# First version of a two-layer gated block in raw Bass: on-chip routing plans, expert matmuls with gathered rows, and a shared FFN with combine, all ordered by hand-written semaphores

A Trainium2 kernel in raw Bass, reviewed for correctness before it was run.

## The reference

~~~python
import numpy as np
import jax
import jax.numpy as jnp
def _softmax(x, axis=-1):
    return jax.nn.softmax(x, axis=axis)
def _gelu(x):
    return jax.nn.gelu(x, approximate=True)
def _silu(x):
    return jax.nn.silu(x)
def _sigmoid(x):
    return jax.nn.sigmoid(x)
def _layernorm(x, axis=-1, eps=1e-05):
    m = jnp.mean(x, axis=axis, keepdims=True)
    v = jnp.var(x, axis=axis, keepdims=True)
    return (x - m) / jnp.sqrt(v + eps)
def _scatter_add(tgt, idx, src, axis=0):
    return tgt.at[idx].add(src)
def _segment_sum(src, seg, n):
    return jax.ops.segment_sum(src, seg, n)
kernel_name = 'mk_flamingo_gated_d1_seqx_r4_a14778'
def setup_inputs(seed: int=0):
    np.random.seed(seed)
    _w = jnp.asarray
    def _rec_inputs():
        import jax
        import jax.numpy as jnp
        _rk = jax.random.key(seed)
        x = -0.000125 + 0.9999 * jax.random.normal(jax.random.fold_in(_rk, 1), (4, 512, 512), jnp.float32)
        _lenS = 512 - jax.random.randint(jax.random.fold_in(_rk, 7), (4,), 0, max(1, 512 // 4) + 1, jnp.int32)
        _lenS2 = 512 - jax.random.randint(jax.random.fold_in(_rk, 8), (4,), 0, max(1, 512 // 4) + 1, jnp.int32)
        itok_BxS_13_99985 = jax.random.randint(jax.random.fold_in(_rk, 11), (4, 512), 13, 99986, jnp.int32)
        _ctx_2048P = jax.random.normal(jax.random.fold_in(_rk, 12), (4, 16, 512), jnp.float32)
        _ctx_2048c = jax.random.dirichlet(jax.random.fold_in(_rk, 512), 0.3 * jnp.ones((16,), jnp.float32), (4, 512))
        _ctx_2048t = jnp.einsum('bsk,bkd->bsd', _ctx_2048c, _ctx_2048P)
        _ctx_2048t = _ctx_2048t * jax.lax.rsqrt(jnp.mean(jnp.square(_ctx_2048t)) + 1e-12) * 0.953939
        ctx_2048 = 6.82029e-06 + 0.0200006 * (_ctx_2048t + 0.3 * jax.random.normal(jax.random.fold_in(_rk, 612), (4, 512, 512), jnp.float32))
        _g = jax.random.normal(jax.random.fold_in(_rk, 9001), (2, 1), jnp.float32)
        _g = jnp.sign(_g) * jnp.maximum(jnp.abs(_g), 1.0) + (_g == 0) * 1.0
        g_xattn = _g[0]
        g_ffn = _g[1]
        return (x, itok_BxS_13_99985, ctx_2048, g_xattn, g_ffn)
    x, itok_BxS_13_99985, ctx_2048, g_xattn, g_ffn = _rec_inputs()
    def _L0_xattn_setup():
        import jax, jax.numpy as jnp
        import numpy as np
        B, S, D = (4, 1024, 512)
        E = 4
        F = 2048 // E
        VOCAB = 25000
        key = jax.random.key(seed)
        k1, k2, k3, k4, k5 = jax.random.split(key, 5)
        hidden_states = jax.random.normal(k1, (B, S, D), dtype=jnp.float32)
        token_ids = jax.random.randint(k2, (B, S), 0, VOCAB, dtype=jnp.int64)
        Wg = jax.random.normal(k3, (E, F, D), dtype=jnp.float32) * 0.02
        Wu = jax.random.normal(k4, (E, F, D), dtype=jnp.float32) * 0.02
        Wd = jax.random.normal(k5, (E, D, F), dtype=jnp.float32) * 0.02
        return {'hidden_states': hidden_states, 'token_ids': token_ids, 'Wg': Wg, 'Wu': Wu, 'Wd': Wd}
    _L0_xattn_all = _L0_xattn_setup()
    _L0_xattn_in = {k: v for k, v in _L0_xattn_all.items() if k in ()}
    del _L0_xattn_all
    def _L0_ffn_setup():
        import jax, jax.numpy as jnp
        import numpy as np
        H = 512
        E = 16
        I = 128
        IS = 512
        TOP_K = 2
        B, S = (1, 512)
        key = jax.random.key(seed)
        ks = jax.random.split(key, 9)
        std = 0.02
        return {'hidden_states': jax.random.normal(ks[0], (B, S, H), dtype=jnp.float32), 'gate_w': jax.random.normal(ks[1], (E, H), dtype=jnp.float32) * std, 'w1': jax.random.normal(ks[2], (E, I, H), dtype=jnp.float32) * std, 'w2': jax.random.normal(ks[3], (E, H, I), dtype=jnp.float32) * std, 'w3': jax.random.normal(ks[4], (E, I, H), dtype=jnp.float32) * std, 'ws_gate': jax.random.normal(ks[5], (IS, H), dtype=jnp.float32) * std, 'ws_up': jax.random.normal(ks[6], (IS, H), dtype=jnp.float32) * std, 'ws_down': jax.random.normal(ks[7], (H, IS), dtype=jnp.float32) * std, 'shared_gate_w': jax.random.normal(ks[8], (1, H), dtype=jnp.float32) * std}
    _L0_ffn_all = _L0_ffn_setup()
    _L0_ffn_in = {k: v for k, v in _L0_ffn_all.items() if k in ('gate_w', 'w1', 'w2', 'w3', 'ws_gate', 'ws_up', 'ws_down', 'shared_gate_w')}
    del _L0_ffn_all
    return {'x': x, 'itok_BxS_13_99985': itok_BxS_13_99985, 'ctx_2048': ctx_2048, 'g_xattn': g_xattn, 'g_ffn': g_ffn, 'L0_ffn_gate_w': _L0_ffn_in['gate_w'], 'L0_ffn_w1': _L0_ffn_in['w1'], 'L0_ffn_w2': _L0_ffn_in['w2'], 'L0_ffn_w3': _L0_ffn_in['w3'], 'L0_ffn_ws_gate': _L0_ffn_in['ws_gate'], 'L0_ffn_ws_up': _L0_ffn_in['ws_up'], 'L0_ffn_ws_down': _L0_ffn_in['ws_down'], 'L0_ffn_shared_gate_w': _L0_ffn_in['shared_gate_w']}
def reference(x, itok_BxS_13_99985, ctx_2048, g_xattn, g_ffn, L0_ffn_gate_w, L0_ffn_w1, L0_ffn_w2, L0_ffn_w3, L0_ffn_ws_gate, L0_ffn_ws_up, L0_ffn_ws_down, L0_ffn_shared_gate_w):
    import jax
    import jax.numpy as jnp
    def _L0_xattn_ref(hidden_states, token_ids, Wg, Wu, Wd):
        import jax, jax.numpy as jnp
        import numpy as np
        B, S, D = (4, 1024, 512)
        E = 4
        F = 2048 // E
        VOCAB = 25000
        tokens_per_expert = VOCAB // E
        tid = jnp.clip(token_ids, 0, VOCAB - 1)
        expert_ids = jnp.minimum(tid // tokens_per_expert, E - 1)
        out = jnp.zeros_like(hidden_states)
        for e in range(E):
            g = jax.nn.silu(jnp.einsum('bsd,fd->bsf', hidden_states, Wg[e]))
            u = jnp.einsum('bsd,fd->bsf', hidden_states, Wu[e])
            y = jnp.einsum('bsf,df->bsd', g * u, Wd[e])
            out = jnp.where((expert_ids == e)[..., None], y, out)
        return out
    def _L0_ffn_ref(hidden_states, gate_w, w1, w2, w3, ws_gate, ws_up, ws_down, shared_gate_w):
        import jax, jax.numpy as jnp
        import numpy as np
        H = 512
        E = 16
        I = 128
        IS = 512
        TOP_K = 2
        B, S = (1, 512)
        b, s, h = hidden_states.shape
        x = hidden_states.reshape(-1, h)
        T = x.shape[0]
        router_logits = x @ gate_w.T
        routing = jax.nn.softmax(router_logits.astype(jnp.float32), axis=-1)
        topw, sel = jax.lax.top_k(routing, TOP_K)
        topw = topw / jnp.sum(topw, axis=-1, keepdims=True)
        topw = topw.astype(x.dtype)
        combine = jnp.zeros((T, E), dtype=x.dtype).at[jnp.arange(T)[:, None], sel].set(topw)
        hmid = jax.nn.silu(jnp.einsum('th,eih->tei', x, w1)) * jnp.einsum('th,eih->tei', x, w3)
        hmid = hmid * combine[:, :, None]
        moe_out = jnp.einsum('tei,ehi->th', hmid, w2)
        shared = jax.nn.silu(x @ ws_gate.T) * (x @ ws_up.T) @ ws_down.T
        shared = jax.nn.sigmoid(x @ shared_gate_w.T) * shared
        return (moe_out + shared).reshape(b, s, h)
    x = x + jnp.tanh(g_xattn[0]) * _L0_xattn_ref(_layernorm(x, axis=-1), itok_BxS_13_99985, ctx_2048, ctx_2048, ctx_2048)
    x = x + jnp.tanh(g_ffn[0]) * _L0_ffn_ref(_layernorm(x, axis=-1), L0_ffn_gate_w, L0_ffn_w1, L0_ffn_w2, L0_ffn_w3, L0_ffn_ws_gate, L0_ffn_ws_up, L0_ffn_ws_down, L0_ffn_shared_gate_w)
    return x
_drawn_inputs = setup_inputs
def setup_inputs(seed=0):
    import zlib
    import numpy as np
    out = dict(_drawn_inputs(seed))
    spreads = {}
    factors = {'L0_ffn_gate_w': 3.642,
     'L0_ffn_w1': 3.464,
     'L0_ffn_w2': 3.4,
     'L0_ffn_w3': 3.407,
     'L0_ffn_shared_gate_w': 8.0}
    for name, (base, spread) in spreads.items():
        noise = np.random.default_rng([zlib.crc32(name.encode()), seed]).standard_normal(out[name].shape)
        drawn = base * np.exp(spread * noise) if base else spread * noise
        out[name] = jnp.asarray(drawn.astype(out[name].dtype))
    for name, factor in factors.items():
        out[name] = (out[name] * factor).astype(out[name].dtype)
    return out
~~~

## The kernel

A first version; none has passed the check yet.

The kernel computes the token-id-routed expert layer and then the top-2 MoE with a shared expert, both behind layernorms and tanh gates. Tokens are sorted into 128-row expert tiles by a plan built with scans and one-hot matmuls. Rows are gathered and scattered by indirect DMA, and each phase runs as a software pipeline. Semaphores start at a credit so that prologue, loop and epilogue can share one wait formula. During the MoE phase the sync queue already prefetches the first two tiles of the shared expert.

~~~python
from contextlib import ExitStack
import numpy as np
import concourse.bass as bass
from concourse import mybir
ALU = mybir.AluOpType
ACT = mybir.ActivationFunctionType
AX_X = mybir.AxisListType.X
F32 = mybir.dt.float32
I32 = mybir.dt.int32
U32 = mybir.dt.uint32
P = 128
TOKENS, D, KD = 2048, 512, 4
COLS = TOKENS // P
XE, VOCAB = 4, 25000
E, INNER = 16, 128
TOPK = 2
XT = TOKENS // P + XE - 1
MT = TOPK * TOKENS // P + E - 1
LG = E + 1
ROW = 576
EPS = 1e-5
CREDIT = 2
C_ID, C_TRI, C_ONE, C_IOTA, C_STEP, C_RANK, C_TOK, C_PAD, C_END = np.cumsum(
    [0, P, P, P, P, 16, 16, COLS, XT]).tolist()
def constants():
    t = np.zeros((P, C_END), np.float32)
    p = np.arange(P)
    t[:, C_ID:C_ID + P] = np.eye(P)
    t[:, C_TRI:C_TRI + P] = p[:, None] < p[None, :]
    t[:, C_ONE:C_ONE + P] = 1.0
    t[:, C_IOTA:C_IOTA + P] = p[None, :]
    t[:, C_STEP:C_STEP + 16] = P * np.arange(16)[None, :]
    t[:, C_RANK:C_RANK + 16] = 16 - np.arange(16)[None, :]
    t[:, C_TOK:C_TOK + COLS] = p[:, None] * COLS + np.arange(COLS)[None, :] + 1
    t[:, C_PAD:C_PAD + XT] = TOKENS + 1 + P * np.arange(XT)[None, :] + p[:, None]
    return t
def build(nc, x, ids, ctx_t, gates, w13_t, w2_t, gu_t, dn_t, rt_t, consts, out):
    with ExitStack() as stack:
        def sb(name, shape, dt=F32):
            return stack.enter_context(nc.sbuf_tensor(name, shape, dt))
        def sem(name):
            return stack.enter_context(nc.semaphore(name))
        x1_rows = nc.dram_tensor("x1_rows", [TOKENS + XT * P, ROW], F32).ap()
        z_rows = nc.dram_tensor("z_rows", [TOKENS + XT * P, D], F32).ap()
        y_rows = nc.dram_tensor("y_rows", [MT * P, D], F32).ap()
        ctx_w = sb("ctx_w", [P, XE * KD * D])
        w13 = sb("w13", [P, E * KD * 2 * INNER])
        w2 = sb("w2", [P, E * D])
        gu_w = sb("gu_w", [P, KD, 2 * D])
        dn_w = sb("dn_w", [P, KD, D])
        rt_w = sb("rt_w", [P, KD, LG])
        cst = sb("cst", [P, C_END])
        gate_in = sb("gate_in", [P, 2])
        gate = sb("gate", [P, 2])
        nhalf = sb("nhalf", [P, 1])
        ids_i = sb("ids_i", [P, COLS], I32)
        ids_f = sb("ids_f", [P, COLS])
        xin = [sb(f"xin{b}", [P, D]) for b in range(4)]
        xn = [sb(f"xn{b}", [P, D]) for b in range(2)]
        xT = [sb(f"xT{b}", [P, D]) for b in range(2)]
        sg = [sb(f"sg{b}", [P, D]) for b in range(2)]
        hT = [sb(f"hT{b}", [P, D]) for b in range(2)]
        x1l = [sb(f"x1l{b}", [P, ROW]) for b in range(2)]
        z = [sb(f"z{b}", [P, D]) for b in range(2)]
        zT = [sb(f"zT{b}", [P, D]) for b in range(2)]
        bn1 = [sb(f"bn1_{b}", [P, 6]) for b in range(2)]
        bn2 = [sb(f"bn2_{b}", [P, 6]) for b in range(2)]
        mv1 = [sb(f"mv1_{b}", [P, 2]) for b in range(2)]
        mv2 = [sb(f"mv2_{b}", [P, 2]) for b in range(2)]
        ve1 = [sb(f"ve1_{b}", [P, 1]) for b in range(2)]
        ve2 = [sb(f"ve2_{b}", [P, 1]) for b in range(2)]
        rs1 = [sb(f"rs1_{b}", [P, 1]) for b in range(2)]
        rs2 = [sb(f"rs2_{b}", [P, 1]) for b in range(2)]
        load_idx = [sb(f"load_idx{b}", [P, 1], U32) for b in range(4)]
        store_idx = [sb(f"store_idx{b}", [P, 1], U32) for b in range(4)]
        y_idx = [sb(f"y_idx{b}", [P, 2], U32) for b in range(2)]
        x_take = sb("x_take", [P, XT], U32)
        x_put = sb("x_put", [P, XT], U32)
        x_exp = sb("x_exp", [P, XT], I32)
        m_take = sb("m_take", [P, MT], U32)
        m_exp = sb("m_exp", [P, MT], I32)
        m_slot = sb("m_slot", [P, TOPK, COLS], U32)
        logits = sb("logits", [P, COLS, LG])
        scales = sb("scales", [P, 3, COLS])
        bank = [stack.enter_context(nc.psum_tensor(f"bank{b}", [P, 512], F32)) for b in range(8)]
        ident = cst[:, C_ID:C_ID + P]
        s_small, s_ctx, s_rt = sem("s_small"), sem("s_ctx"), sem("s_rt")
        s_w13, s_w2, s_sh = sem("s_w13"), sem("s_w2"), sem("s_sh")
        s_lg_in = sem("s_lg_in")
        waited = {nc.vector: sem("dve_waited"), nc.gpsimd: sem("pool_waited")}
        s_gate, s_exp, s_zero = sem("s_gate"), sem("s_exp"), sem("s_zero")
        x_bn1, x_ag1, x_bn2, x_ag2 = (sem(n) for n in ("x_bn1", "x_ag1", "x_bn2", "x_ag2"))
        dve_chain = sem("dve_chain")
        plan_tot, plan_cnt = sem("plan_tot"), sem("plan_cnt")
        plan_hot, plan_inv, plan_ready = sem("plan_hot"), sem("plan_inv"), sem("plan_ready")
        take_idx, put_idx = sem("take_idx"), sem("put_idx")
        x_loaded = [sem(f"x_loaded{b}") for b in range(4)]
        z_stored = [sem(f"z_stored{b}") for b in range(2)]
        x1_stored = [sem(f"x1_stored{b}") for b in range(2)]
        stats1, rstd1, xn_ready = sem("stats1"), sem("rstd1"), sem("xn_ready")
        xT_turned, xT_ready = sem("xT_turned"), sem("xT_ready")
        g_done, g_silu, h_ready = sem("g_done"), sem("g_silu"), sem("h_ready")
        hT_turned, hT_ready = sem("hT_turned"), sem("hT_ready")
        y_done, x1_ready = sem("y_done"), sem("x1_ready")
        stats2, rstd2, z_ready = sem("stats2"), sem("rstd2"), sem("z_ready")
        zT_turned, zT_ready = sem("zT_turned"), sem("zT_ready")
        lg_done, lg_ready = sem("lg_done"), sem("lg_ready")
        m_loaded = [sem(f"m_loaded{b}") for b in range(2)]
        m_stored = [sem(f"m_stored{b}") for b in range(2)]
        m_turned, m_zT = sem("m_turned"), sem("m_zT")
        m_gu, m_silu, m_h = sem("m_gu"), sem("m_silu"), sem("m_h")
        m_hturned, m_hT = sem("m_hturned"), sem("m_hT")
        m_y, m_yout = sem("m_y"), sem("m_yout")
        s_zin = [sem(f"s_zin{b}") for b in range(2)]
        s_x1in = [sem(f"s_x1in{b}") for b in range(2)]
        s_yin = [sem(f"s_yin{b}") for b in range(2)]
        s_out = [sem(f"s_out{b}") for b in range(2)]
        s_turned, s_zT = sem("s_turned"), sem("s_zT")
        s_gu, s_silu, s_h = sem("s_gu"), sem("s_silu"), sem("s_h")
        s_hturned, s_hT = sem("s_hturned"), sem("s_hT")
        s_y, s_r1, s_r2, s_r = sem("s_y"), sem("s_r1"), sem("s_r2"), sem("s_r")
        def wait(eng, semaphore, value):
            if not (isinstance(value, int) and value <= 0):
                eng.wait_ge(semaphore, value)
        def wait_alone(eng, semaphore, value):
            eng.wait_ge(semaphore, value)
            eng.sem_inc(waited[eng], 1)
        def done(t):
            return t + 1 + CREDIT
        def dma_done(n):
            return 16 * (n + 2)
        def swdma_done(n):
            return 16 * (n + 1)
        def dma_start_value(eng, sems):
            for s in sems:
                eng.sem_inc(s, 16)
        def start_value(eng, sems):
            for s in sems:
                eng.sem_inc(s, CREDIT)
        def plan_views(region, experts, choices, tiles):
            at, views = 0, {}
            for name, n in (("hot", choices * COLS * P), ("where", choices * COLS * tiles),
                            ("scan", experts * COLS), ("slot", experts * COLS),
                            ("any", experts * COLS), ("cnt", experts * 16), ("p1", experts * COLS),
                            ("pick", choices * experts * COLS), ("tot", experts), ("ntile", experts),
                            ("end", experts), ("off", experts), ("val", choices * COLS),
                            ("in_tile", choices * COLS), ("tile", choices * COLS),
                            ("vali", choices * COLS), ("in_tilei", choices * COLS),
                            ("tilei", choices * COLS), ("tok", tiles),
                            ("pad", tiles), ("p0", experts * COLS),
                            ("m0", COLS), ("m1", COLS), ("m2", COLS)):
                views[name] = region[:, at:at + n]
                if name == "any":
                    views["ge"] = region[:, at:at + experts * tiles]
                    assert tiles <= 3 * 16
                at += n
            assert at <= region.shape[1], at
            return views
        x_plan = plan_views(w2, XE, 1, XT)
        m_plan = plan_views(ctx_w, E, TOPK, MT)
        def three(ap, a):
            return ap.rearrange("p (a b) -> p a b", a=a)
        def plan_pe(pe, number, views, experts, choices, tiles):
            tot, hot, where = views["tot"], views["hot"], views["where"]
            pe.wait_ge(plan_tot, number)
            nc.tensor.matmul(bank[1][:, 0:experts], cst[:, C_TRI:C_TRI + P], tot, start=True, stop=True)
            nc.tensor.matmul(bank[2][:, 0:experts], cst[:, C_ONE:C_ONE + P], tot, start=True,
                             stop=True).then_inc(plan_cnt, 1)
            pe.wait_ge(plan_hot, number)
            for n in range(choices * COLS):
                last = nc.tensor.matmul(bank[3][:, 0:tiles], hot[:, n * P:(n + 1) * P],
                                        where[:, n * tiles:(n + 1) * tiles],
                                        start=(n == 0), stop=(n == choices * COLS - 1))
            last.then_inc(plan_inv, 1)
        def plan_dve(link, dve, number, v, experts, choices, tiles, take, exp_of_tile, picks, put=None, slots=None):
            e_c = [P, experts, COLS]
            any_ = three(v["any"], experts)
            if choices == 1:
                any_ = picks[0]
            else:
                link(nc.vector.tensor_tensor(any_, picks[0], picks[1], ALU.add))
            link(nc.vector.tensor_reduce(v["tot"], any_, AX_X, ALU.add))
            dve.sem_inc(plan_tot, 1)
            any_flat = v["any"] if choices > 1 else v["pick"]
            link(nc.vector.memset(v["p1"], 1.0))
            link(nc.vector.tensor_tensor_scan(v["scan"], v["p1"], any_flat, 0.0, ALU.mult, ALU.add))
            scan = three(v["scan"], experts)
            dve.wait_ge(plan_cnt, number)
            link(nc.vector.tensor_tensor(three(v["cnt"], experts),
                                         bank[2][:, 0:experts].unsqueeze(2).to_broadcast([P, experts, 16]),
                                         cst[:, C_STEP:C_STEP + 16].unsqueeze(1).to_broadcast([P, experts, 16]),
                                         ALU.is_gt))
            link(nc.vector.tensor_reduce(v["ntile"], three(v["cnt"], experts), AX_X, ALU.add))
            link(nc.vector.tensor_tensor_scan(v["end"], v["p1"][:, 0:experts], v["ntile"], 0.0, ALU.mult, ALU.add))
            link(nc.vector.tensor_tensor(v["off"], v["end"], v["ntile"], ALU.subtract))
            link(nc.vector.tensor_scalar(v["off"], v["off"], float(P), -1.0, ALU.mult, ALU.add))
            link(nc.vector.tensor_tensor(v["off"], v["off"], bank[1][:, 0:experts], ALU.add))
            link(nc.vector.tensor_tensor(v["off"], v["off"], v["tot"], ALU.add))
            link(nc.vector.tensor_tensor(v["off"], v["off"], scan[:, :, COLS - 1], ALU.subtract))
            link(nc.vector.tensor_tensor(three(v["slot"], experts), scan,
                                         v["off"].unsqueeze(2).to_broadcast(e_c), ALU.add))
            for n, pick in enumerate(picks):
                link(nc.vector.tensor_tensor(three(v["p0"], experts), pick, three(v["slot"], experts), ALU.mult))
                link(nc.vector.tensor_reduce(v["val"][:, n * COLS:(n + 1) * COLS],
                                             three(v["p0"], experts).rearrange("p e c -> p c e"), AX_X, ALU.add))
            if slots is not None:
                link(nc.vector.tensor_copy(slots, three(v["val"], choices)))
            vali, in_i, tile_i = (v[n].bitcast(I32) for n in ("vali", "in_tilei", "tilei"))
            link(nc.vector.tensor_copy(vali, v["val"]))
            nc.vector.tensor_scalar(in_i, vali, P - 1, None, ALU.bitwise_and)
            link(nc.vector.tensor_scalar(tile_i, vali, 7, None, ALU.logical_shift_right))
            nc.vector.tensor_copy(v["in_tile"], in_i)
            link(nc.vector.tensor_copy(v["tile"], tile_i))
            n_all = choices * COLS
            nc.vector.tensor_tensor(three(v["hot"], n_all),
                                    cst[:, C_IOTA:C_IOTA + P].unsqueeze(1).to_broadcast([P, n_all, P]),
                                    v["in_tile"].unsqueeze(2).to_broadcast([P, n_all, P]), ALU.is_equal)
            where = three(v["where"], n_all)
            link(nc.vector.tensor_tensor(where, cst[:, C_IOTA:C_IOTA + tiles].unsqueeze(1).to_broadcast([P, n_all, tiles]),
                                         v["tile"].unsqueeze(2).to_broadcast([P, n_all, tiles]), ALU.is_equal))
            for n in range(choices):
                part = where[:, n * COLS:(n + 1) * COLS, :]
                last = nc.vector.tensor_tensor(part, part, cst[:, C_TOK:C_TOK + COLS].unsqueeze(2)
                                               .to_broadcast([P, COLS, tiles]), ALU.mult)
            link(last)
            dve.sem_inc(plan_hot, 1)
            link(nc.vector.tensor_tensor(three(v["ge"], tiles),
                                         cst[:, C_IOTA:C_IOTA + tiles].unsqueeze(2).to_broadcast([P, tiles, experts]),
                                         v["end"].unsqueeze(1).to_broadcast([P, tiles, experts]), ALU.is_ge))
            link(nc.vector.tensor_reduce(v["tok"], three(v["ge"], tiles), AX_X, ALU.add))
            link(nc.vector.tensor_scalar(exp_of_tile, v["tok"], float(experts - 1), None, ALU.min))
            dve.wait_ge(plan_inv, number)
            inv = bank[3][:, 0:tiles]
            link(nc.vector.tensor_scalar(take, inv, -1.0, 0.0, ALU.add, ALU.max))
            if put is not None:
                link(nc.vector.tensor_scalar(v["pad"], inv, 0.0, None, ALU.is_equal))
                link(nc.vector.tensor_tensor(v["pad"], v["pad"], cst[:, C_PAD:C_PAD + XT], ALU.mult))
                link(nc.vector.tensor_tensor(v["pad"], v["pad"], inv, ALU.add))
                link(nc.vector.tensor_scalar(put, v["pad"], -1.0, None, ALU.add))
            dve.sem_inc(plan_ready, 1)
        X_STEP, X_FIRST = 4, 4
        def x_steps(eng, step):
            for k in range(-1, X_FIRST):
                step(k, 0)
            trips = (XT - 1 - X_FIRST) // X_STEP
            with eng.Fori(0, trips) as i:
                for u in range(X_STEP):
                    step(X_FIRST + u, i)
            for k in range(X_FIRST + trips * X_STEP, XT + 3):
                step(k, 0)
        def pair_steps(eng, tiles, step):
            for k in (-1, 0):
                step(k, 0)
            trips = (tiles - 2) // 2
            with eng.Fori(0, trips) as i:
                for u in range(2):
                    step(1 + u, i)
            for k in range(1 + 2 * trips, tiles + 1):
                step(k, 0)
        def inside(k, tiles, i):
            return not isinstance(i, int) or 0 <= k < tiles
        block = stack.enter_context(nc.Block())
        @block.sync
        def _(sp):
            dma_start_value(sp, s_zin + s_x1in)
            for e in range(XE):
                n = KD * D
                sp.dma_start(ctx_w[:, e * n:(e + 1) * n], ctx_t[:, e * n:(e + 1) * n]).then_inc(s_ctx, 16)
            for e in range(0, E, 4):
                n = KD * 2 * INNER
                sp.dma_start(w13[:, e * n:(e + 4) * n], w13_t[:, e * n:(e + 4) * n]).then_inc(s_w13, 16)
            sp.dma_start(gu_w[:], gu_t).then_inc(s_sh, 16)
            sp.dma_start(dn_w[:], dn_t).then_inc(s_sh, 16)
            sp.wait_ge(plan_ready, 1)
            for e in range(0, E, 4):
                sp.dma_start(w2[:, e * D:(e + 4) * D], w2_t[:, e * D:(e + 4) * D]).then_inc(s_w2, 16)
            for b in range(2):
                n = (XT - 1 - b) // 2
                sp.wait_ge(x1_stored[b], swdma_done(n))
                sp.wait_ge(z_stored[b], swdma_done(n))
            sp.dma_start(logits[:], x1_rows[0:TOKENS, :].rearrange("(p c) d -> p c d", c=COLS)[:, :, D:D + LG],
                         ).then_inc(s_lg_in, 16)
            z_by_col = z_rows[0:TOKENS, :].rearrange("(p c) d -> p c d", c=COLS)
            x1_by_col = x1_rows[0:TOKENS, :].rearrange("(p c) d -> p c d", c=COLS)
            out_by_col = out.rearrange("(p c) d -> p c d", c=COLS)
            def store_y(k, i):
                b = k % 2
                sp.wait_ge(m_yout, done(k + 2 * i))
                sp.dma_start(y_rows[bass.ds((k + 2 * i) * P, P), :], xn[b][:]).then_inc(m_stored[b], 16)
            def load_shared(k, i):
                b = k % 2
                wait(sp, s_turned, done(k - 2 + 2 * i))
                sp.dma_start(xin[2 + b][:], z_by_col[:, bass.ds(k + 2 * i, 1), :].rearrange("p c d -> p (c d)")).then_inc(s_zin[b], 16)
                wait(sp, s_out[b], dma_done(k // 2 - 1 + i))
                sp.dma_start(z[b][:], x1_by_col[:, bass.ds(k + 2 * i, 1), 0:D].rearrange("p c d -> p (c d)")).then_inc(s_x1in[b], 16)
            def store_out(k, i):
                b = k % 2
                sp.wait_ge(s_r, done(k + 2 * i))
                sp.dma_start(out_by_col[:, bass.ds(k + 2 * i, 1), :].rearrange("p c d -> p (c d)"), z[b][:]).then_inc(s_out[b], 16)
            def m_step(k, i):
                if inside(k - 1, MT, i):
                    store_y(k - 1, i)
            load_shared(0, 0)
            load_shared(1, 0)
            pair_steps(sp, MT, m_step)
            def s_step(k, i):
                if inside(k - 1, COLS, i):
                    store_out(k - 1, i)
                    if inside(k + 1, COLS, i):
                        load_shared(k + 1, i)
            for k in (1,):
                s_step(k, 0)
            trips = (COLS - 3) // 2
            with sp.Fori(0, trips) as i:
                for u in range(2):
                    s_step(2 + u, i)
            for k in range(2 + 2 * trips, COLS + 1):
                s_step(k, 0)
            for b in range(2):
                sp.wait_ge(s_out[b], dma_done(COLS // 2 - 1))
        @block.gpsimd
        def _(pool):
            dma_start_value(pool, m_stored + s_out)
            start_value(pool, [rstd1, rstd2])
            nc.gpsimd.memset(nhalf[:], -0.5)
            for b in range(2):
                last = nc.gpsimd.memset(x1l[b][:, D:ROW], 0.0)
            last.then_inc(s_zero, 1)
            pool.wait_ge(s_zero, 1)
            pool.wait_ge(plan_ready, 1)
            def rstd(k, i, stats, ve, mv, rs, ready):
                b = k % 2
                pool.wait_ge(stats, done(k + X_STEP * i))
                nc.gpsimd.tensor_tensor(rs[b][:], ve[b][:], nhalf[:], ALU.pow).then_inc(ready, 1)
            def gather_x(k, i):
                b = k % 4
                t = k + X_STEP * i
                wait(pool, x1_ready, done(t - 4))
                nc.gpsimd.tensor_copy(load_idx[b][:], x_take[:, bass.ds(t, 1)]).then_inc(take_idx, 1)
                wait_alone(pool, take_idx, t + 1)
                nc.gpsimd.indirect_dma_start(out=xin[b][:], out_offset=None, in_=x,
                                             in_offset=bass.IndirectOffsetOnAxis(load_idx[b][:], 0),
                                             ).then_inc(x_loaded[b], 16)
            def scatter(k, i, rows, buf, ready, stored):
                b = k % 2
                wait_alone(pool, ready, done(k + X_STEP * i))
                nc.gpsimd.indirect_dma_start(out=rows, out_offset=bass.IndirectOffsetOnAxis(store_idx[k % 4][:], 0),
                                             in_=buf[b][:], in_offset=None).then_inc(stored[b], 16)
            def put_index(k, i):
                pool.wait_ge(z_ready, done(k + X_STEP * i))
                nc.gpsimd.tensor_copy(store_idx[k % 4][:], x_put[:, bass.ds(k + X_STEP * i, 1)]).then_inc(put_idx, 1)
                pool.wait_ge(put_idx, k + X_STEP * i + 1)
            def x_step(k, i):
                if inside(k + 1, XT, i):
                    rstd(k + 1, i, stats1, ve1, mv1, rs1, rstd1)
                if inside(k - 2, XT, i):
                    put_index(k - 2, i)
                    scatter(k - 2, i, z_rows, z, z_ready, z_stored)
                if inside(k - 3, XT, i):
                    scatter(k - 3, i, x1_rows, x1l, lg_ready, x1_stored)
                if inside(k - 1, XT, i):
                    rstd(k - 1, i, stats2, ve2, mv2, rs2, rstd2)
                if inside(k + 3, XT, i):
                    gather_x(k + 3, i)
            for t in range(2):
                gather_x(t, 0)
            x_steps(pool, x_step)
            pool.wait_ge(plan_ready, 2)
            for b in range(2):
                pool.wait_ge(z_stored[b], swdma_done((XT - 1 - b) // 2))
            def gather_z(k, i):
                b = k % 2
                t = k + 2 * i
                wait(pool, m_turned, done(t - 2))
                nc.gpsimd.tensor_copy(load_idx[b][:], m_take[:, bass.ds(t, 1)]).then_inc(take_idx, 1)
                wait_alone(pool, take_idx, XT + t + 1)
                nc.gpsimd.indirect_dma_start(out=xin[b][:], out_offset=None, in_=z_rows,
                                             in_offset=bass.IndirectOffsetOnAxis(load_idx[b][:], 0),
                                             ).then_inc(m_loaded[b], 16)
            gather_z(0, 0)
            with pool.Fori(0, (MT - 1) // 2) as i:
                gather_z(1, i)
                gather_z(2, i)
            for b in range(2):
                pool.wait_ge(m_stored[b], dma_done((MT - 1 - b) // 2))
            def gather_y(k, i):
                b = k % 2
                t = k + 2 * i
                wait(pool, s_r, done(t - 2))
                nc.gpsimd.tensor_copy(y_idx[b][:, 0:1], m_slot[:, 0, bass.ds(t, 1)])
                nc.gpsimd.tensor_copy(y_idx[b][:, 1:2], m_slot[:, 1, bass.ds(t, 1)]).then_inc(take_idx, 1)
                wait_alone(pool, take_idx, XT + MT + t + 1)
                for n, buf in enumerate((xin[b], xn[b])):
                    nc.gpsimd.indirect_dma_start(out=buf[:], out_offset=None, in_=y_rows,
                                                 in_offset=bass.IndirectOffsetOnAxis(y_idx[b][:, n:n + 1], 0),
                                                 ).then_inc(s_yin[b], 16)
            with pool.Fori(0, COLS // 2) as i:
                gather_y(0, i)
                gather_y(1, i)
        @block.scalar
        def _(act):
            start_value(act, [xT_ready, g_silu, hT_ready, zT_ready, m_zT, m_silu, m_yout, s_zT, s_silu, s_hT])
            act.dma_start(ids_i[:], ids).then_inc(s_small, 16)
            act.dma_start(cst[:], consts).then_inc(s_small, 16)
            act.dma_start(gate_in[:], gates).then_inc(s_small, 16)
            act.dma_start(rt_w[:], rt_t).then_inc(s_rt, 16)
            act.wait_ge(s_small, 48)
            nc.scalar.activation(gate[:], gate_in[:], ACT.Tanh).then_inc(s_gate, 1)
            def copy_out(dst, src, width, ready):
                nc.scalar.activation(dst[:, 0:width], src[:, 0:width], ACT.Copy).then_inc(ready, 1)
            def x_step(k, i):
                t = k + X_STEP * i
                if inside(k, XT, i):
                    act.wait_ge(g_done, done(t))
                    wait(act, hT_turned, done(t - 2))
                    nc.scalar.activation(sg[k % 2][:], bank[1 + k % 2][:], ACT.Silu).then_inc(g_silu, 1)
                if inside(k + 1, XT, i):
                    act.wait_ge(xT_turned, done(t + 1))
                    wait(act, g_done, done(t - 1))
                    copy_out(xT[(k + 1) % 2], bank[0], D, xT_ready)
                if inside(k - 2, XT, i):
                    act.wait_ge(zT_turned, done(t - 2))
                    wait(act, lg_done, done(t - 4))
                    copy_out(zT[k % 2], bank[6], D, zT_ready)
                if inside(k, XT, i):
                    act.wait_ge(hT_turned, done(t))
                    wait(act, y_done, done(t - 2))
                    copy_out(hT[k % 2], bank[3], D, hT_ready)
            x_steps(act, x_step)
            probs = m_plan["p0"]
            act.wait_ge(s_exp, 1)
            nc.scalar.activation(probs, probs, ACT.Exp)
            nc.scalar.activation(m_plan["m2"], logits[:, :, E], ACT.Exp, scale=-1.0).then_inc(s_exp, 1)
            def m_step(k, i):
                t = k + 2 * i
                if inside(k, MT, i):
                    act.wait_ge(m_gu, done(t))
                    wait(act, m_hturned, done(t - 2))
                    nc.scalar.activation(sg[k % 2][:, 0:INNER], bank[1 + k % 2][:, 0:INNER], ACT.Silu).then_inc(m_silu, 1)
                if inside(k + 1, MT, i):
                    act.wait_ge(m_turned, done(t + 1))
                    wait(act, m_gu, done(t - 1))
                    copy_out(xT[(k + 1) % 2], bank[(0, 3)[(k + 1) % 2]], D, m_zT)
                if inside(k - 1, MT, i):
                    act.wait_ge(m_y, done(t - 1))
                    wait(act, m_stored[(k - 1) % 2], dma_done((k - 1) // 2 - 1 + i))
                    copy_out(xn[(k - 1) % 2], bank[4 + (k - 1) % 2], D, m_yout)
            pair_steps(act, MT, m_step)
            def s_step(k, i):
                t = k + 2 * i
                if inside(k, COLS, i):
                    act.wait_ge(s_gu, done(t))
                    wait(act, s_hturned, done(t - 2))
                    nc.scalar.activation(sg[k % 2][:], bank[1 + k % 2][:], ACT.Silu).then_inc(s_silu, 1)
                if inside(k + 1, COLS, i):
                    act.wait_ge(s_turned, done(t + 1))
                    wait(act, s_gu, done(t - 1))
                    copy_out(xT[(k + 1) % 2], bank[0], D, s_zT)
                if inside(k, COLS, i):
                    act.wait_ge(s_hturned, done(t))
                    wait(act, s_y, done(t - 2))
                    copy_out(hT[k % 2], bank[3], D, s_hT)
            pair_steps(act, COLS, s_step)
        @block.vector
        def _(dve):
            start_value(dve, [stats1, xn_ready, h_ready, x1_ready, stats2, z_ready, lg_ready,
                              m_h, m_hT, s_h, s_r1, s_r2, s_r])
            chain = [0]
            def link(ins):
                chain[0] += 1
                ins.then_inc(dve_chain, 1)
                dve.wait_ge(dve_chain, chain[0])
            dve.wait_ge(s_small, 48)
            link(nc.vector.tensor_copy(ids_f[:], ids_i[:]))
            pick = three(x_plan["pick"], XE)
            link(nc.vector.memset(pick[:, 0, :], 1.0))
            for e in range(1, XE):
                link(nc.vector.tensor_scalar(pick[:, e, :], ids_f[:], float(e * (VOCAB // XE)), None, ALU.is_ge))
            for e in range(XE - 1):
                link(nc.vector.tensor_tensor(pick[:, e, :], pick[:, e, :], pick[:, e + 1, :], ALU.subtract))
            plan_dve(link, dve, 1, x_plan, XE, 1, XT, x_take[:], x_exp[:], [pick], put=x_put[:])
            def stat(k, i, src, bn, mv, ve, ready, s_bn, s_ag):
                b, n = k % 2, k + X_STEP * i + 1
                nc.vector.bn_stats(bn[b][:], src).then_inc(s_bn, 1)
                wait_alone(dve, s_bn, n)
                nc.vector.bn_aggr(mv[b][:], bn[b][:]).then_inc(s_ag, 1)
                dve.wait_ge(s_ag, n)
                nc.vector.tensor_scalar(ve[b][:], mv[b][:, 1:2], EPS, None, ALU.add).then_inc(ready, 1)
            def x_step(k, i):
                t = k + X_STEP * i
                if inside(k + 1, XT, i):
                    dve.wait_ge(x_loaded[(k + 1) % 4], swdma_done((k + 1) // 4 + i))
                    stat(k + 1, i, xin[(k + 1) % 4][:], bn1, mv1, ve1, stats1, x_bn1, x_ag1)
                if inside(k - 2, XT, i):
                    b = k % 2
                    dve.wait_ge(rstd2, done(t - 2))
                    wait(dve, z_stored[b], swdma_done((k - 2) // 2 - 1 + 2 * i))
                    wait(dve, zT_turned, done(t - 4))
                    nc.vector.tensor_scalar(z[b][:], x1l[b][:, 0:D], mv2[b][:, 0:1], rs2[b][:],
                                            ALU.subtract, ALU.mult).then_inc(z_ready, 1)
                if inside(k + 1, XT, i):
                    b = (k + 1) % 2
                    dve.wait_ge(rstd1, done(t + 1))
                    wait(dve, xT_turned, done(t - 1))
                    nc.vector.tensor_scalar(xn[b][:], xin[(k + 1) % 4][:], mv1[b][:, 0:1], rs1[b][:],
                                            ALU.subtract, ALU.mult).then_inc(xn_ready, 1)
                if inside(k, XT, i):
                    dve.wait_ge(g_silu, done(t))
                    nc.vector.tensor_tensor(sg[k % 2][:], sg[k % 2][:], bank[1 + k % 2][:], ALU.mult).then_inc(h_ready, 1)
                if inside(k - 3, XT, i):
                    dve.wait_ge(lg_done, done(t - 3))
                    nc.vector.tensor_copy(x1l[(k - 3) % 2][:, D:D + LG], bank[7][:, 0:LG]).then_inc(lg_ready, 1)
                if inside(k - 1, XT, i):
                    b = (k - 1) % 2
                    dve.wait_ge(y_done, done(t - 1))
                    wait(dve, x1_stored[b], swdma_done((k - 1) // 2 - 1 + 2 * i))
                    nc.vector.scalar_tensor_tensor(out=x1l[b][:, 0:D], in0=bank[4 + b][:], scalar=gate[:, 0:1],
                                                   in1=xin[(k - 1) % 4][:], op0=ALU.mult, op1=ALU.add).then_inc(x1_ready, 1)
                    dve.wait_ge(x1_ready, done(t - 1))
                    stat(k - 1, i, x1l[b][:, 0:D], bn2, mv2, ve2, stats2, x_bn2, x_ag2)
            dve.wait_ge(s_gate, 1)
            x_steps(dve, x_step)
            v = m_plan
            dve.wait_ge(s_lg_in, 16)
            lg = logits[:, :, 0:E]
            c_e = [P, COLS, E]
            pr, wk = (three(v[n], COLS) for n in ("p0", "p1"))
            link(nc.vector.tensor_reduce(v["m0"], lg, AX_X, ALU.max))
            link(nc.vector.tensor_tensor(pr, lg, v["m0"].unsqueeze(2).to_broadcast(c_e), ALU.subtract))
            dve.sem_inc(s_exp, 1)
            dve.wait_ge(s_exp, 2)
            link(nc.vector.tensor_reduce(v["m0"], pr, AX_X, ALU.add))
            link(nc.vector.reciprocal(v["m1"], v["m0"]))
            link(nc.vector.tensor_tensor(pr, pr, v["m1"].unsqueeze(2).to_broadcast(c_e), ALU.mult))
            rank = cst[:, C_RANK:C_RANK + E].unsqueeze(1).to_broadcast(c_e)
            top = [scales[:, 1, :], scales[:, 2, :]]
            picks = []
            for n in range(TOPK):
                pick = v["pick"][:, n * E * COLS:(n + 1) * E * COLS]
                by_col = pick.rearrange("p (e c) -> p c e", c=COLS)
                link(nc.vector.tensor_reduce(top[n], pr, AX_X, ALU.max))
                link(nc.vector.tensor_tensor(wk, pr, top[n].unsqueeze(2).to_broadcast(c_e), ALU.is_equal))
                link(nc.vector.tensor_tensor(wk, wk, rank, ALU.mult))
                link(nc.vector.tensor_reduce(v["m0"], wk, AX_X, ALU.max))
                link(nc.vector.tensor_tensor(by_col, rank, v["m0"].unsqueeze(2).to_broadcast(c_e), ALU.is_equal))
                picks.append(three(pick, E))
                if n == 0:
                    link(nc.vector.tensor_scalar(wk, by_col, -2.0, None, ALU.mult))
                    link(nc.vector.tensor_tensor(pr, pr, wk, ALU.add))
            link(nc.vector.tensor_tensor(v["m0"], top[0], top[1], ALU.add))
            link(nc.vector.reciprocal(v["m1"], v["m0"]))
            for n in range(TOPK):
                link(nc.vector.tensor_tensor(top[n], top[n], v["m1"], ALU.mult))
            link(nc.vector.tensor_scalar(v["m2"], v["m2"], 1.0, None, ALU.add))
            link(nc.vector.reciprocal(scales[:, 0, :], v["m2"]))
            link(nc.vector.tensor_scalar(scales[:], scales[:], gate[:, 1:2], None, ALU.mult))
            plan_dve(link, dve, 2, v, E, TOPK, MT, m_take[:], m_exp[:], picks, slots=m_slot[:])
            def m_step(k, i):
                t = k + 2 * i
                if inside(k, MT, i):
                    b = k % 2
                    dve.wait_ge(m_silu, done(t))
                    nc.vector.tensor_tensor(sg[b][:, 0:INNER], sg[b][:, 0:INNER], bank[1 + b][:, INNER:2 * INNER],
                                            ALU.mult).then_inc(m_h, 1)
                    dve.wait_ge(m_hturned, done(t))
                    wait(dve, m_y, done(t - 2))
                    nc.vector.tensor_copy(hT[b][:, 0:P], bank[6 + b][:, 0:P]).then_inc(m_hT, 1)
            pair_steps(dve, MT, m_step)
            def s_step(k, i):
                t = k + 2 * i
                if inside(k, COLS, i):
                    b = k % 2
                    dve.wait_ge(s_silu, done(t))
                    nc.vector.tensor_tensor(sg[b][:], sg[b][:], bank[6 + b][:], ALU.mult).then_inc(s_h, 1)
                if inside(k - 1, COLS, i):
                    b = (k - 1) % 2
                    n = (k - 1) // 2 + i
                    dve.wait_ge(s_y, done(t - 1))
                    dve.wait_ge(s_x1in[b], dma_done(n))
                    nc.vector.scalar_tensor_tensor(out=z[b][:], in0=bank[4 + b][:], scalar=scales[:, 0, bass.ds(t - 1, 1)],
                                                   in1=z[b][:], op0=ALU.mult, op1=ALU.add).then_inc(s_r1, 1)
                    dve.wait_ge(s_r1, done(t - 1))
                    dve.wait_ge(s_yin[b], 32 * (n + 1))
                    nc.vector.scalar_tensor_tensor(out=z[b][:], in0=xin[b][:], scalar=scales[:, 1, bass.ds(t - 1, 1)],
                                                   in1=z[b][:], op0=ALU.mult, op1=ALU.add).then_inc(s_r2, 1)
                    dve.wait_ge(s_r2, done(t - 1))
                    nc.vector.scalar_tensor_tensor(out=z[b][:], in0=xn[b][:], scalar=scales[:, 2, bass.ds(t - 1, 1)],
                                                   in1=z[b][:], op0=ALU.mult, op1=ALU.add).then_inc(s_r, 1)
            pair_steps(dve, COLS, s_step)
        @block.tensor
        def _(pe):
            start_value(pe, [xT_turned, g_done, hT_turned, y_done, zT_turned, lg_done,
                             m_turned, m_gu, m_hturned, m_y, s_turned, s_gu, s_hturned, s_y])
            pe.wait_ge(s_small, 48)
            plan_pe(pe, 1, x_plan, XE, 1, XT)
            def turn(dst, src, chunks, turned):
                for c in range(chunks):
                    last = nc.tensor.transpose(dst[:, c * P:(c + 1) * P], src[:, c * P:(c + 1) * P], ident)
                last.then_inc(turned, 1)
            def product(dst, lhs, rhs, finished):
                for c in range(KD):
                    last = nc.tensor.matmul(dst, lhs[:, c * P:(c + 1) * P], rhs(c), start=(c == 0), stop=(c == KD - 1))
                last.then_inc(finished, 1)
            def expert(table, t, top):
                return pe.value_load(table[0:1, bass.ds(t, 1)], min_val=0, max_val=top - 1)
            pe.wait_ge(plan_ready, 1)
            pe.wait_ge(s_ctx, 16 * XE)
            pe.wait_ge(s_rt, 16)
            def x_step(k, i):
                t = k + X_STEP * i
                if inside(k, XT, i):
                    e = expert(x_exp, t, XE)
                    pe.wait_ge(xT_ready, done(t))
                    wait(pe, h_ready, done(t - 2))
                    product(bank[1 + k % 2][:], xT[k % 2],
                            lambda c: ctx_w[:, bass.ds(e * (KD * D) + c * D, D)], g_done)
                if inside(k + 1, XT, i):
                    pe.wait_ge(xn_ready, done(t + 1))
                    wait(pe, xT_ready, done(t))
                    turn(bank[0], xn[(k + 1) % 2], KD, xT_turned)
                if inside(k - 2, XT, i):
                    pe.wait_ge(z_ready, done(t - 2))
                    wait(pe, zT_ready, done(t - 3))
                    turn(bank[6], z[k % 2], KD, zT_turned)
                if inside(k - 1, XT, i):
                    e = expert(x_exp, t - 1, XE)
                    b = (k - 1) % 2
                    pe.wait_ge(hT_ready, done(t - 1))
                    wait(pe, x1_ready, done(t - 3))
                    product(bank[4 + b][:], hT[b], lambda c: ctx_w[:, bass.ds(e * (KD * D) + c * D, D)], y_done)
                if inside(k, XT, i):
                    pe.wait_ge(h_ready, done(t))
                    wait(pe, hT_ready, done(t - 1))
                    turn(bank[3], sg[k % 2], KD, hT_turned)
                if inside(k - 2, XT, i):
                    pe.wait_ge(zT_ready, done(t - 2))
                    wait(pe, lg_ready, done(t - 3))
                    product(bank[7][:, 0:LG], zT[k % 2], lambda c: rt_w[:, c, :], lg_done)
            x_steps(pe, x_step)
            pe.wait_ge(lg_ready, done(XT - 1))
            pe.wait_ge(x1_ready, done(XT - 1))
            plan_pe(pe, 2, m_plan, E, TOPK, MT)
            pe.wait_ge(plan_ready, 2)
            pe.wait_ge(s_w13, 16 * (E // 4))
            pe.wait_ge(s_w2, 16 * (E // 4))
            n13 = KD * 2 * INNER
            def m_step(k, i):
                t = k + 2 * i
                if inside(k, MT, i):
                    e = expert(m_exp, t, E)
                    pe.wait_ge(m_zT, done(t))
                    wait(pe, m_h, done(t - 2))
                    product(bank[1 + k % 2][:, 0:2 * INNER], xT[k % 2],
                            lambda c: w13[:, bass.ds(e * n13 + c * 2 * INNER, 2 * INNER)], m_gu)
                if inside(k + 1, MT, i):
                    b = (k + 1) % 2
                    pe.wait_ge(m_loaded[b], swdma_done((k + 1) // 2 + i))
                    wait(pe, m_zT, done(t - 1))
                    turn(bank[(0, 3)[b]], xin[b], KD, m_turned)
                if inside(k - 1, MT, i):
                    b = (k - 1) % 2
                    e = expert(m_exp, t - 1, E)
                    pe.wait_ge(m_hT, done(t - 1))
                    wait(pe, m_yout, done(t - 3))
                    nc.tensor.matmul(bank[4 + b][:], hT[b][:, 0:P], w2[:, bass.ds(e * D, D)],
                                     start=True, stop=True).then_inc(m_y, 1)
                if inside(k, MT, i):
                    pe.wait_ge(m_h, done(t))
                    wait(pe, m_hT, done(t - 2))
                    turn(bank[6 + k % 2], sg[k % 2], 1, m_hturned)
            pair_steps(pe, MT, m_step)
            pe.wait_ge(m_yout, done(MT - 1))
            pe.wait_ge(m_hT, done(MT - 1))
            pe.wait_ge(s_sh, 32)
            def s_step(k, i):
                t = k + 2 * i
                if inside(k, COLS, i):
                    b = k % 2
                    pe.wait_ge(s_zT, done(t))
                    wait(pe, s_h, done(t - 2))
                    for half, dst in enumerate((bank[1 + b], bank[6 + b])):
                        for c in range(KD):
                            last = nc.tensor.matmul(dst[:], xT[b][:, c * P:(c + 1) * P],
                                                    gu_w[:, c, half * D:(half + 1) * D],
                                                    start=(c == 0), stop=(c == KD - 1))
                    last.then_inc(s_gu, 1)
                if inside(k + 1, COLS, i):
                    b = (k + 1) % 2
                    pe.wait_ge(s_zin[b], dma_done((k + 1) // 2 + i))
                    wait(pe, s_zT, done(t))
                    turn(bank[0], xin[2 + b], KD, s_turned)
                if inside(k - 1, COLS, i):
                    b = (k - 1) % 2
                    pe.wait_ge(s_hT, done(t - 1))
                    wait(pe, s_r1, done(t - 3))
                    product(bank[4 + b][:], hT[b], lambda c: dn_w[:, c, :], s_y)
                if inside(k, COLS, i):
                    pe.wait_ge(s_h, done(t))
                    wait(pe, s_hT, done(t - 1))
                    turn(bank[3], sg[k % 2], KD, s_hturned)
            pair_steps(pe, COLS, s_step)
def kernel(**inputs):
    import concourse.bacc as bacc
    from concourse.bass_utils import run_bass_kernel_spmd
    def a(name):
        return np.asarray(inputs[name])
    def turned(w):
        w = np.moveaxis(w, -1, 0)
        w = w.reshape((w.shape[0] // P, P) + w.shape[1:])
        w = np.moveaxis(w, 0, -2)
        return np.ascontiguousarray(w)
    w13 = np.concatenate([a("L0_ffn_w1"), a("L0_ffn_w3")], axis=1)
    gu = np.concatenate([a("L0_ffn_ws_gate"), a("L0_ffn_ws_up")], axis=0)
    rt = np.concatenate([a("L0_ffn_gate_w"), a("L0_ffn_shared_gate_w")], axis=0)
    ids = a("itok_BxS_13_99985").reshape(P, COLS)
    gates = np.repeat(np.stack([a("g_xattn"), a("g_ffn")], axis=1), P, axis=0)
    arrays = {
        "x": np.ascontiguousarray(a("x").reshape(TOKENS, D)),
        "ids": np.ascontiguousarray(ids),
        "ctx_t": turned(a("ctx_2048")).reshape(P, -1),
        "gates": np.ascontiguousarray(gates),
        "w13_t": turned(w13).reshape(P, -1),
        "w2_t": turned(a("L0_ffn_w2")).reshape(P, -1),
        "gu_t": turned(gu),
        "dn_t": turned(a("L0_ffn_ws_down")),
        "rt_t": turned(rt),
        "consts": constants(),
    }
    nc = bacc.Bacc("TRN2", target_bir_lowering=False, num_devices=1)
    aps = [nc.dram_tensor(n, v.shape, mybir.dt.from_np(v.dtype), kind="ExternalInput").ap()
           for n, v in arrays.items()]
    out = nc.dram_tensor("out", [TOKENS, D], F32, kind="ExternalOutput").ap()
    build(nc, *aps, out)
    r = run_bass_kernel_spmd(nc, [arrays], core_ids=[0])
    return r.results[0]["out"].reshape(a("x").shape)
~~~

## The check

The check is the build for the chip, then a run in the instruction-level simulator with its race detector on. The run must end, and the outputs must be finite and agree with the reference within bounds. The ways it can end:

A. it passes
B. a data race: two accesses to the same memory (SBUF, PSUM or DRAM) that nothing orders, a PSUM bank conflict among them
C. a semaphore race: a wait that different increments can meet, or an increment or clear that is not ordered with a wait and can change what the wait sees
D. deadlock or hang: instructions wait on each other for ever, whether the build finds the cycle, the simulator stops, or the run times out
E. NaN or inf turns up in an output or on the way
F. wrong values: finite, but they differ from the reference by more than the check allows
G. a read of memory that was never written or still holds another tile's data, or an access out of bounds
H. the build refuses the kernel: no space, an operand or instruction that the hardware rules do not allow, or a check of the builder such as low-precision accumulation
I. the chip stops the program with an error

## The review, before the run

**Space.** SBUF comes to roughly 194 KiB per partition: `w13` 64, `ctx_w` and `w2` 32 each, `gu_w` 16, `dn_w` 8, and about 40 for the rest. That is under the usable 208 KiB. The eight PSUM tensors are one bank each. About 83 semaphores are used. The plan views end at 8046 of 8192 columns in `ctx_w`, and `ge` needs 752 of the 768 columns it overlays.

**Plan.** Slot is the exclusive prefix over partitions, plus the rank inside the partition, plus 128 times the first tile. `put` sends padding to distinct rows above TOKENS, and padding gathers row 0. The `w2` load waits for `plan_ready`, so it cannot overwrite the x plan. The m plan writes `ctx_w` only after `s_lg_in`, which follows every x-phase store.

**x phase (19 tiles).** The loop covers k = 4..15 and the tail 16..21.
- `xin` is refilled after `x1_ready` of t-4.
- `z` and `x1l` are rewritten after the stores of t-2.
- `store_idx` is reused after both scatters of t-4.
- Banks 0, 3, 6 and 7 wait for the previous tile's read. Banks 1/2 and 4/5 wait for the read of t-2.
- Walking step k through all engines finds no cycle.

**m phase (47 tiles).** The loop covers 1..44 and the tail 45..47. `m_stored` ends at 400 and 384, matching `dma_done(23)` and `dma_done(22)`. `gather_z` needs only `m_turned` of t-2. Bank hand-overs are covered by `plan_ready`, `lg_ready` and `x1_ready`. No cycle was found.

**Shared phase.** This is the place that deserves the least trust. SP issues `load_shared(0, 0)` and `load_shared(1, 0)` early. Every later load sits behind a store in SP's `s_step`: `store_out(k - 1, i)`, then `load_shared(k + 1, i)`.

PE's `s_step(k)` runs the gate/up product of tile k, then the transpose of tile k+1. Only then does it run the down product of tile k-1, which raises `s_y`. Take k = 1, i = 0:

- PE reaches `pe.wait_ge(s_zin[b], dma_done((k + 1) // 2 + i))` with b = 0. The value is `dma_done(1)` = 48. `s_zin[0]` holds 16 (start) + 16 (tile 0) = 32, so tile 2's load must arrive.
- SP, in `s_step(1)`, is inside `store_out(0, 0)` at `sp.wait_ge(s_r, done(...))`, which needs 3. `s_r` holds its credit of 2. `load_shared(2, 0)` comes after this wait.
- DVE raises `s_r` for tile 0 in its step 1, after `dve.wait_ge(s_y, done(t - 1))`, which needs 3. `s_y` holds 2.
- PE raises `s_y` for tile 0 in step 1, after the transpose it is stuck on. At k = 0, `inside(-1, ...)` is false, so the product cannot have run earlier.

The cycle is PE → SP → DVE → PE. No other code loads tile 2, and no DMA in flight raises `s_zin[0]`. ACT's step 1 then stops at `s_turned`. The cycle does not depend on timing. The `xin[2 + b]` load needs only `s_turned` of t-2, but SP's program order ties it to the output store. Issuing that load before the store's wait, or running the down product before the next transpose, would break the cycle.

**Doubtful, but probably fine.**
- `m_stored`, `s_out`, `s_zin` and `s_x1in` are raised by 16 before their first DMA use. The Trainium skill's page "DMA: Bandwidth & Descriptors" asks for zero there, so a checker may object.
- `waited[eng]` requires the block's engine object to equal `nc.vector` or `nc.gpsimd`.
- The per-partition scalar `scales[:, 0, bass.ds(t - 1, 1)]` has a register offset, and `ALU.pow` runs on GpSimd. Either could be refused at build.

**Numerics.** Everything is fp32, and indices are exact below 2^24. The softmax `exp` runs after subtracting the maximum. Columns D:ROW of `x1l` are cleared before the scatter, and all 47 `y_rows` tiles are written. No unwritten read was found.

Chances: A 3%, B 5%, C 5%, D 72%, E 1%, F 2%, G 2%, H 9%, I 1%.

Forecast: D

## The result

The version deadlocked.

~~~text
DeadlockException: Deadlock detected!
simulate(): machine quiescent with 5 timeline(s) still parked — deadlock:
  core 0 I-122: parked on SemWait { wait: SyncWait { sync_type: semaphore, id: 182, ant_name: Some("s_r"), wait_mode: sem_ge_imm, wait_value: Some(3), wait_reg: None }, receive_overhead_ns: 0 }
  core 0 I-3326: parked on SemWait { wait: SyncWait { sync_type: semaphore, id: 164, ant_name: Some("s_zin0"), wait_mode: sem_ge_reg, wait_value: None, wait_reg: Some("PE_tmp_3323") }, receive_overhead_ns: 12 }
  core 0 I-3448: parked on SemWait { wait: SyncWait { sync_type: semaphore, id: 182, ant_name: Some("s_r"), wait_mode: sem_ge_reg, wait_value: None, wait_reg: Some("Pool_tmp_598") }, receive_overhead_ns: 8 }
  core 0 I-3464: parked on SemWait { wait: SyncWait { sync_type: semaphore, id: 179, ant_name: Some("s_y"), wait_mode: sem_ge_reg, wait_value: None, wait_reg: Some("DVE_tmp_1570") }, receive_overhead_ns: 11 }
  core 0 I-928: parked on SemWait { wait: SyncWait { sync_type: semaphore, id: 172, ant_name: Some("s_turned"), wait_mode: sem_ge_reg, wait_value: None, wait_reg: Some("Activation_tmp_924") }, receive_overhead_ns: 4 }
  Core 0: PE waits for SP, SP waits for DVE, DVE waits for PE.
  The program has branches, so an instruction said to be still to come may never run.
  Core 0: PE is stuck at I-3326 (EventSemaphore, just before kernel.py:598): s_zin0 (Sem164) is 32 and must be >= 48. SP I-124 (DMACopy, kernel.py:293) would add 16, but comes 1 instruction after I-122, where SP is stuck; 1 more instruction would add to it.
  Core 0: SP is stuck at I-122 (DMACopy, kernel.py:299): s_r (Sem182) is 2 and must be >= 3. DVE I-1597 (TensorScalarPtr, kernel.py:587) would add 1, but comes 7 instructions after I-3464, where DVE is stuck; 3 more instructions would add to it.
  Core 0: DVE is stuck at I-3464 (FusedRegOps, just before kernel.py:580): s_y (Sem179) is 2 and must be >= 3. PE I-3340 (Matmult, kernel.py:602) would add 1, but comes 10 instructions after I-3326, where PE is stuck; 3 more instructions would add to it.
  Core 0: ACT is stuck at I-928 (RegisterAlu, just before kernel.py:410): s_turned (Sem172) is 4 and must be >= 5. PE I-3330 (Matmult, kernel.py:598) would add 1, but comes 4 instructions after I-3326, where PE is stuck; 1 more instruction would add to it.
  Core 0: PL is stuck at I-3448 (FusedRegOps, just before kernel.py:390): s_r (Sem182) is 2 and must be >= 3. DVE I-1597 (TensorScalarPtr, kernel.py:587) would add 1, but comes 7 instructions after I-3464, where DVE is stuck; 3 more instructions would add to it.
~~~

## The repair

A later version passed the same check. Against the failing version:

~~~diff
--- before.py
+++ after.py
@@ -287,12 +287,14 @@
                 b = k % 2
                 sp.wait_ge(m_yout, done(k + 2 * i))
                 sp.dma_start(y_rows[bass.ds((k + 2 * i) * P, P), :], xn[b][:]).then_inc(m_stored[b], 16)
-            def load_shared(k, i):
-                b = k % 2
+            def load_z(k, i):
                 wait(sp, s_turned, done(k - 2 + 2 * i))
-                sp.dma_start(xin[2 + b][:], z_by_col[:, bass.ds(k + 2 * i, 1), :].rearrange("p c d -> p (c d)")).then_inc(s_zin[b], 16)
-                wait(sp, s_out[b], dma_done(k // 2 - 1 + i))
-                sp.dma_start(z[b][:], x1_by_col[:, bass.ds(k + 2 * i, 1), 0:D].rearrange("p c d -> p (c d)")).then_inc(s_x1in[b], 16)
+                sp.dma_start(xin[2 + k % 2][:], z_by_col[:, bass.ds(k + 2 * i, 1), :].rearrange("p c d -> p (c d)"),
+                             ).then_inc(s_zin[k % 2], 16)
+            def load_x1(k, i):
+                wait(sp, s_out[k % 2], dma_done(k // 2 - 1 + i))
+                sp.dma_start(z[k % 2][:], x1_by_col[:, bass.ds(k + 2 * i, 1), 0:D].rearrange("p c d -> p (c d)"),
+                             ).then_inc(s_x1in[k % 2], 16)
             def store_out(k, i):
                 b = k % 2
                 sp.wait_ge(s_r, done(k + 2 * i))
@@ -300,14 +302,17 @@
             def m_step(k, i):
                 if inside(k - 1, MT, i):
                     store_y(k - 1, i)
-            load_shared(0, 0)
-            load_shared(1, 0)
+            for k in range(2):
+                load_z(k, 0)
+                load_x1(k, 0)
             pair_steps(sp, MT, m_step)
             def s_step(k, i):
+                if inside(k + 1, COLS, i):
+                    load_z(k + 1, i)
                 if inside(k - 1, COLS, i):
                     store_out(k - 1, i)
-                    if inside(k + 1, COLS, i):
-                        load_shared(k + 1, i)
+                if inside(k + 1, COLS, i):
+                    load_x1(k + 1, i)
             for k in (1,):
                 s_step(k, 0)
             trips = (COLS - 3) // 2
@@ -374,7 +379,7 @@
                 wait(pool, m_turned, done(t - 2))
                 nc.gpsimd.tensor_copy(load_idx[b][:], m_take[:, bass.ds(t, 1)]).then_inc(take_idx, 1)
                 wait_alone(pool, take_idx, XT + t + 1)
-                nc.gpsimd.indirect_dma_start(out=xin[b][:], out_offset=None, in_=z_rows,
+                nc.gpsimd.indirect_dma_start(out=xin[b][:], out_offset=None, in_=z_rows[0:TOKENS, :],
                                              in_offset=bass.IndirectOffsetOnAxis(load_idx[b][:], 0),
                                              ).then_inc(m_loaded[b], 16)
             gather_z(0, 0)
~~~

## Which parts matter

Each of these was run through the same check:

- only the part of the repair at lines 377 to 377 (from `nc.gpsimd.indirect_dma_start(out=xin[b][:], out_offset=None, in_=z_row`) of the failing version: deadlocked, as before
- the repair without its part at lines 377 to 377 (from `nc.gpsimd.indirect_dma_start(out=xin[b][:], out_offset=None, in_=z_row`) of the failing version: passed the check

## Why

**The fault.** It lies in the order of two SP calls in the shared phase. In SP's `s_step`, `store_out(k - 1, i)` comes first and `load_shared(k + 1, i)` after it. SP works in program order, so the load of tile k+1 cannot start until tile k-1 is finished. PE's `s_step` needs the reverse: the transpose of tile k+1 stands before the down product of tile k-1.

**The order of events.** The first step after the two prefetched tiles is k = 1, with i = 0. SP has loaded tiles 0 and 1 early. `s_zin[0]` holds 16 from `dma_start_value` and 16 from tile 0, so 32. That satisfies `dma_done(0)` = 32 for tile 0's transpose. Tile 1 uses `s_zin[1]`.

- **PE, code order in step 1:** gate/up product of tile 1; `pe.wait_ge(s_zin[b], dma_done((k + 1) // 2 + i))` with b = 0 and value `dma_done(1)` = 48; transpose of tile 2; down product of tile 0, which raises `s_y`. PE parks at 32 against 48, before the product.
- **SP, code order in step 1:** `sp.wait_ge(s_r, done(k + 2 * i))` for tile 0, value `done(0)` = 3; the store; then `load_shared(2, 0)`, whose first DMA raises `s_zin[0]`. SP parks at 2 against 3, before the load.
- **DVE, code order in step 1:** the multiply for tile 1; `dve.wait_ge(s_y, done(t - 1))`, value 3; then the three combines, the last raising `s_r`. DVE parks at 2 against 3, before them.

So PE waits for SP, SP for DVE, and DVE for PE, as the tool prints. The 2s are the starting `CREDIT`.

The other two parked engines are victims. ACT needs `s_turned` at `done(2)` = 5 and finds 4: the credit plus two transposes. Pool needs `s_r` at 3 in `gather_y`. Its first two tiles passed on the credit, so it is at tile 2.

**The repair.** `load_shared` is split into `load_z` and `load_x1`, and `s_step` calls `load_z(k + 1, i)` before `store_out(k - 1, i)`. In step 1, `load_z(2, 0)` waits only for `s_turned` at `done(0)` = 3; the failing run had reached 4. `s_zin[0]` reaches 48, PE transposes tile 2 and runs tile 0's down product. `s_y` and then `s_r` rise, and SP stores.

This cures the fault. `xin[2 + b]` is read only by PE's transpose in this phase, and from tile 2 on the `s_turned` wait puts each refill after that read.

`load_x1` rightly stays behind the store, because `z[b]` holds tile k-1's result until it has been written out. Its wait on `s_out` is unchanged.

**What has nothing to do with it.** Narrowing the `gather_z` source to `z_rows[0:TOKENS, :]` is irrelevant here. Alone it deadlocked as before, and the repair without it passed. By reading, the new `for k in range(2)` prologue issues the same four DMAs in the same order. The lifted `inside(k + 1, COLS, i)` test also changes nothing, since k runs from 1 to COLS.

**Not settled.** The SP edit was run only as a whole, so the early `load_z` is singled out by reading, not by a run of its own. Moving PE's down product ahead of the transpose would by reading also break the cycle (not run). No run shows why the `gather_z` source was narrowed.

## On a chip

By the code, a chip that reaches this phase would hang too: the three waits block one another whatever the timing, and nothing else raises the missing counts. The Trainium skill's "Debugging Trainium Hangs" lists an unsatisfiable set of semaphore waits among the usual kernel-level causes, so a stalled execute is to be expected (not run on a chip).

## The review in hindsight

The review was right in letter and cause. The deciding step was to set SP's program order beside PE's for one step with numbers: `s_zin[0]` at 32 against 48, `s_r` at 2 against 3, and "`load_shared(2, 0)` comes after this wait". It also checked that k = 0 could not have run the down product, because `inside(-1, ...)` is false. The tool names the same cycle with the same counts.

Its first proposed remedy, issuing the load before the store's wait, is what the repair does. Its second, reordering PE, was not run.

It named ACT as a further stalled engine but not Pool, which parks on the same `s_r` in `gather_y`. That changes nothing in the forecast.

The build doubts did not come true in this check: the `ALU.pow` on GpSimd, the register-offset scalar and the `waited` lookup are all unchanged in the version that passed. The same holds for the DMA semaphores raised by 16 beforehand, though a pass in the simulator does not show how a chip treats those.

## What to carry to other kernels

When one in-order queue issues both the load of a later tile and the store of an earlier one, list what the consumer must run between them. If the consumer touches the later tile before finishing the earlier one, the load must stand ahead of the store's wait on that queue, still behind the wait that frees its own buffer. Test the first step after the prefetched tiles with real semaphore values, since the prologue and starting credits can hide the cycle until then. A helper that bundles two loads with different release conditions deserves to be split: here one buffer was free after a transpose and the other only after the store.
